# Feed-forward phase: transposing the third layer norm's rows for the next tile on VectorE, with the statistics and rstd schedule moved to match

A Trainium2 kernel in raw Bass, reviewed for correctness before it was run.

## The reference

~~~python
import numpy as np
import jax
import jax.numpy as jnp
def _softmax(x, axis=-1):
    return jax.nn.softmax(x, axis=axis)
def _gelu(x):
    return jax.nn.gelu(x, approximate=True)
def _silu(x):
    return jax.nn.silu(x)
def _sigmoid(x):
    return jax.nn.sigmoid(x)
def _layernorm(x, axis=-1, eps=1e-05):
    m = jnp.mean(x, axis=axis, keepdims=True)
    v = jnp.var(x, axis=axis, keepdims=True)
    return (x - m) / jnp.sqrt(v + eps)
def _scatter_add(tgt, idx, src, axis=0):
    return tgt.at[idx].add(src)
def _segment_sum(src, seg, n):
    return jax.ops.segment_sum(src, seg, n)
kernel_name = 'mk_decoder_preln_d1_seqx_r2_945b1c'
def setup_inputs(seed: int=0):
    np.random.seed(seed)
    _w = jnp.asarray
    def _rec_inputs():
        import jax
        import jax.numpy as jnp
        _rk = jax.random.key(seed)
        x = -0.0002928 + 1 * jax.random.normal(jax.random.fold_in(_rk, 1), (4, 1024, 512), jnp.float32)
        _lenS = 1024 - jax.random.randint(jax.random.fold_in(_rk, 7), (4,), 0, max(1, 1024 // 4) + 1, jnp.int32)
        _lenS2 = 64 - jax.random.randint(jax.random.fold_in(_rk, 8), (4,), 0, max(1, 64 // 4) + 1, jnp.int32)
        _ctx_1024P = jax.random.normal(jax.random.fold_in(_rk, 11), (4, 16, 512), jnp.float32)
        _ctx_1024c = jax.random.dirichlet(jax.random.fold_in(_rk, 511), 0.3 * jnp.ones((16,), jnp.float32), (4, 64))
        _ctx_1024t = jnp.einsum('bsk,bkd->bsd', _ctx_1024c, _ctx_1024P)
        _ctx_1024t = _ctx_1024t * jax.lax.rsqrt(jnp.mean(jnp.square(_ctx_1024t)) + 1e-12) * 0.953939
        ctx_1024 = -1.39393e-06 + 0.999914 * (_ctx_1024t + 0.3 * jax.random.normal(jax.random.fold_in(_rk, 611), (4, 64, 512), jnp.float32))
        _validS = jnp.arange(1024)[None, :] < _lenS[:, None]
        _validS2 = jnp.arange(64)[None, :] < _lenS2[:, None]
        _causal = jnp.tril(jnp.ones((1024, 1024), dtype=bool))
        mask_Bx1xSxS2_ik1 = jnp.where(jnp.broadcast_to(_validS2[:, None, None, :], (4, 1, 1024, 64)), 1, 0).astype(jnp.int32)
        return (x, ctx_1024, mask_Bx1xSxS2_ik1)
    x, ctx_1024, mask_Bx1xSxS2_ik1 = _rec_inputs()
    def _L0_attn_setup():
        import jax, jax.numpy as jnp
        import numpy as np
        B, S, E, H, BS = (4, 2048, 512, 512, 128)
        key = jax.random.key(seed)
        k1, k2, k3, k4 = jax.random.split(key, 4)
        x = jax.random.normal(k1, (B, S, E), dtype=jnp.float32)
        W_qkv = jax.random.normal(k2, (E, 3 * H), dtype=jnp.float32) * E ** (-0.5)
        W_out = jax.random.normal(k3, (H, H), dtype=jnp.float32) * H ** (-0.5)
        b_out = jax.random.normal(k4, (H,), dtype=jnp.float32) * 0.01
        return {'x': x, 'W_qkv': W_qkv, 'W_out': W_out, 'b_out': b_out}
    _L0_attn_all = _L0_attn_setup()
    _L0_attn_in = {k: v for k, v in _L0_attn_all.items() if k in ('W_qkv', 'W_out', 'b_out')}
    del _L0_attn_all
    def _L0_xattn_setup():
        import jax, jax.numpy as jnp
        import numpy as np
        HIDDEN = 512
        HEADS = 16
        HEAD_DIM = HIDDEN // HEADS
        SCALE = HEAD_DIM ** (-0.5)
        NEG_INF = -1000000000.0
        def _split_heads(x):
            B, S, _ = x.shape
            return x.reshape(B, S, HEADS, HEAD_DIM).transpose(0, 2, 1, 3)
        key = jax.random.key(seed)
        ks = jax.random.split(key, 12)
        B, Sq, Sk = (2, 1024, 1024)
        inp = {'query': jax.random.normal(ks[0], (B, Sq, HIDDEN), jnp.float32), 'key': jax.random.normal(ks[1], (B, Sk, HIDDEN), jnp.float32), 'value': jax.random.normal(ks[2], (B, Sk, HIDDEN), jnp.float32), 'mask': jax.random.randint(ks[3], (B, 1, Sq, Sk), 0, 2, jnp.int32), 'Wq': jax.random.normal(ks[4], (HIDDEN, HIDDEN), jnp.float32) * 0.02, 'bq': jax.random.normal(ks[5], (HIDDEN,), jnp.float32) * 0.02, 'Wk': jax.random.normal(ks[6], (HIDDEN, HIDDEN), jnp.float32) * 0.02, 'bk': jax.random.normal(ks[7], (HIDDEN,), jnp.float32) * 0.02, 'Wv': jax.random.normal(ks[8], (HIDDEN, HIDDEN), jnp.float32) * 0.02, 'bv': jax.random.normal(ks[9], (HIDDEN,), jnp.float32) * 0.02, 'Wo': jax.random.normal(ks[10], (HIDDEN, HIDDEN), jnp.float32) * 0.02}
        return inp
    _L0_xattn_all = _L0_xattn_setup()
    _L0_xattn_in = {k: v for k, v in _L0_xattn_all.items() if k in ('Wq', 'bq', 'Wk', 'bk', 'Wv', 'bv', 'Wo')}
    del _L0_xattn_all
    def _L0_ffn_setup():
        import jax, jax.numpy as jnp
        import numpy as np
        N_EMBD = 512
        N_STATE = 2048
        key = jax.random.key(seed)
        k_x, k_w1, k_b1, k_w2, k_b2 = jax.random.split(key, 5)
        x = jax.random.normal(k_x, (4, 1024, N_EMBD), dtype=jnp.float32)
        w1 = jax.random.normal(k_w1, (N_EMBD, N_STATE), dtype=jnp.float32) * (1.0 / np.sqrt(N_EMBD))
        b1 = jax.random.normal(k_b1, (N_STATE,), dtype=jnp.float32) * 0.02
        w2 = jax.random.normal(k_w2, (N_STATE, N_EMBD), dtype=jnp.float32) * (1.0 / np.sqrt(N_STATE))
        b2 = jax.random.normal(k_b2, (N_EMBD,), dtype=jnp.float32) * 0.02
        return {'x': x, 'w1': w1, 'b1': b1, 'w2': w2, 'b2': b2}
    _L0_ffn_all = _L0_ffn_setup()
    _L0_ffn_in = {k: v for k, v in _L0_ffn_all.items() if k in ('w1', 'b1', 'w2', 'b2')}
    del _L0_ffn_all
    return {'x': x, 'ctx_1024': ctx_1024, 'mask_Bx1xSxS2_ik1': mask_Bx1xSxS2_ik1, 'L0_attn_W_qkv': _L0_attn_in['W_qkv'], 'L0_attn_W_out': _L0_attn_in['W_out'], 'L0_attn_b_out': _L0_attn_in['b_out'], 'L0_xattn_Wq': _L0_xattn_in['Wq'], 'L0_xattn_bq': _L0_xattn_in['bq'], 'L0_xattn_Wk': _L0_xattn_in['Wk'], 'L0_xattn_bk': _L0_xattn_in['bk'], 'L0_xattn_Wv': _L0_xattn_in['Wv'], 'L0_xattn_bv': _L0_xattn_in['bv'], 'L0_xattn_Wo': _L0_xattn_in['Wo'], 'L0_ffn_w1': _L0_ffn_in['w1'], 'L0_ffn_b1': _L0_ffn_in['b1'], 'L0_ffn_w2': _L0_ffn_in['w2'], 'L0_ffn_b2': _L0_ffn_in['b2']}
def reference(x, ctx_1024, mask_Bx1xSxS2_ik1, L0_attn_W_qkv, L0_attn_W_out, L0_attn_b_out, L0_xattn_Wq, L0_xattn_bq, L0_xattn_Wk, L0_xattn_bk, L0_xattn_Wv, L0_xattn_bv, L0_xattn_Wo, L0_ffn_w1, L0_ffn_b1, L0_ffn_w2, L0_ffn_b2):
    import jax
    import jax.numpy as jnp
    def _L0_attn_ref(x, W_qkv, W_out, b_out):
        import jax, jax.numpy as jnp
        import numpy as np
        B, S, E, H, BS = (4, 2048, 512, 512, 128)
        b, s, e = x.shape
        h = W_out.shape[1]
        nb = s // BS
        qkv = x @ W_qkv
        q, k, v = jnp.split(qkv, 3, axis=-1)
        def blk(t):
            return t.reshape(b, nb, BS, h)
        scale = h ** (-0.5)
        scores = jnp.einsum('bnqd,bnkd->bnqk', blk(q), blk(k)) * scale
        causal = jnp.tril(jnp.ones((BS, BS), dtype=bool))
        scores = jnp.where(causal, scores, -jnp.inf)
        scores = scores - jnp.max(scores, axis=-1, keepdims=True)
        p = jnp.exp(scores)
        p = p / (jnp.sum(p, axis=-1, keepdims=True) + 1e-06)
        out = jnp.einsum('bnqk,bnkd->bnqd', p, blk(v)).reshape(b, s, h)
        return out @ W_out.T + b_out
    def _L0_xattn_ref(query, key, value, mask, Wq, bq, Wk, bk, Wv, bv, Wo):
        import jax, jax.numpy as jnp
        import numpy as np
        HIDDEN = 512
        HEADS = 16
        HEAD_DIM = HIDDEN // HEADS
        SCALE = HEAD_DIM ** (-0.5)
        NEG_INF = -1000000000.0
        def _split_heads(x):
            B, S, _ = x.shape
            return x.reshape(B, S, HEADS, HEAD_DIM).transpose(0, 2, 1, 3)
        B, Sq, _ = query.shape
        q = _split_heads(query @ Wq.T + bq)
        k = _split_heads(key @ Wk.T + bk)
        v = _split_heads(value @ Wv.T + bv)
        scores = jnp.einsum('bhqd,bhkd->bhqk', q, k) * SCALE
        scores = jnp.where(mask == 0, NEG_INF, scores)
        attn = jax.nn.silu(scores)
        out = jnp.einsum('bhqk,bhkd->bhqd', attn, v)
        out = out.transpose(0, 2, 1, 3).reshape(B, Sq, HIDDEN)
        return out @ Wo.T
    def _L0_ffn_ref(x, w1, b1, w2, b2):
        import jax, jax.numpy as jnp
        import numpy as np
        N_EMBD = 512
        N_STATE = 2048
        h = jax.nn.gelu(jnp.einsum('bse,eh->bsh', x, w1) + b1, approximate=False)
        return jnp.einsum('bsh,he->bse', h, w2) + b2
    x = x + _L0_attn_ref(_layernorm(x, axis=-1), L0_attn_W_qkv, L0_attn_W_out, L0_attn_b_out)
    x = x + _L0_xattn_ref(_layernorm(x, axis=-1), ctx_1024, ctx_1024, mask_Bx1xSxS2_ik1, L0_xattn_Wq, L0_xattn_bq, L0_xattn_Wk, L0_xattn_bk, L0_xattn_Wv, L0_xattn_bv, L0_xattn_Wo)
    x = x + _L0_ffn_ref(_layernorm(x, axis=-1), L0_ffn_w1, L0_ffn_b1, L0_ffn_w2, L0_ffn_b2)
    return x
_drawn_inputs = setup_inputs
def setup_inputs(seed=0):
    import zlib
    import numpy as np
    out = dict(_drawn_inputs(seed))
    spreads = {}
    factors = {'L0_attn_b_out': 6.182, 'L0_xattn_bq': 3.485, 'L0_ffn_b1': 5.32, 'L0_ffn_b2': 3.717}
    for name, (base, spread) in spreads.items():
        noise = np.random.default_rng([zlib.crc32(name.encode()), seed]).standard_normal(out[name].shape)
        drawn = base * np.exp(spread * noise) if base else spread * noise
        out[name] = jnp.asarray(drawn.astype(out[name].dtype))
    for name, factor in factors.items():
        out[name] = (out[name] * factor).astype(out[name].dtype)
    return out
~~~

## The kernel before

This version passed the check below.

Parts that the change does not touch are left out, as marked.

~~~python
import concourse.bass as bass
from concourse import mybir
from contextlib import ExitStack
P = 128
BATCH, SEQ, E = 4, 1024, 512
EC = E // P
TILE = 512
NB = TILE // P
TILES = BATCH * SEQ // TILE
TILES_PER_BATCH = SEQ // TILE
KEYS = 64
HEADS, HEAD_DIM = 16, 32
PAIRS = HEADS // 2
HEADS_PER_CHUNK = P // HEAD_DIM
FF = 2048
FC = FF // P
LN_EPS = 1e-5
DEN_EPS = 1e-6
SELF_SCALE = float(E) ** -0.5
CROSS_SCALE = float(HEAD_DIM) ** -0.5
MASKED = -3.0e38
WARM_UP = 9
STAGES = 3
VALUE_BANK = (1, 2, 3, 4)
SELF_BANK = (0, 7)
KEY_BANK = (3, 4)
SCORE_BANK = (0, 1, 2, 3, 5, 6, 7, 0)
OUT_BANK = (3, 4, 5, 1)
BLOCK_BANK = (6, 7, 0, 2)
PROJ_BANK = (3, 4, 5, 1)
LAST_SCORE_BANK = (0, 1, 2, 3, 5, 6, 7, 4)
LAST_OUT_BANK = (0, 1, 5, 6)
LAST_PROJ_BANK = (2, 3, 0, 1)
FIRST_BANK = (4, 5, 6, 7)
LN3_BANK = (7, 5, 6, 4)
def decoder_layer_program(nc, x, ctxT, mask, wqkvT, woutT, b_out, xwqT, bq, xwkT, bk, xwvT, bv, xwoT,
                          w1, b1, w2, b2, out):
    fp32, fp32r, i32 = mybir.dt.float32, mybir.dt.float32r, mybir.dt.int32
    ALU, ACT, AX = mybir.AluOpType, mybir.ActivationFunctionType, mybir.AxisListType
    def product(pe, out_ap, lhs, rhs, start, stop):
        pe.matmul(out_ap, lhs[1], rhs[0], start=start, stop=False)
        pe.matmul(out_ap, lhs[0], rhs[1], start=False, stop=False)
        return pe.matmul(out_ap, lhs[0], rhs[0], start=False, stop=stop)
    def f(ap):
        return ap.bitcast(fp32)
    def cols(n, width=P):
        return slice(n * width, (n + 1) * width)
    x_blocks = x.rearrange("b (n p) e -> (b n) p e", p=P)
    out_blocks = out.rearrange("b (n p) e -> (b n) p e", p=P)
    x2_dram = nc.dram_tensor("x2_dram", (TILES * NB, P, E), fp32).ap()
    keys_dram = nc.dram_tensor("keys_dram", (BATCH, P, EC * KEYS), fp32).ap()
    values_dram = nc.dram_tensor("values_dram", (BATCH, P, E), fp32).ap()
    whole = ExitStack()
    with whole:
        def names(stack):
            def sb(name, shape, dt=fp32):
                return stack.enter_context(nc.sbuf_tensor(name, shape, dt))
            def pair(name, shape):
                return sb(name + "_hi", shape, fp32r), sb(name + "_lo", shape, fp32r)
            def sem(name):
                return stack.enter_context(nc.semaphore(name))
            return sb, pair, sem
        def at(hl, *index):
            return tuple(part[(slice(None),) + index] for part in hl)
        sb, pair, sem = names(whole)
        bank = [whole.enter_context(nc.psum_tensor(f"bank{i}", [P, TILE], fp32)) for i in range(8)]
        ident = sb("ident", [P, P])
        resid = sb("resid", [P, 2, NB, E])
        zn = sb("zn", [P, NB, E])
        zT_parts = sb("zT", [P, 2, EC, TILE], fp32r)
        zT = zT_parts[:, 0, :, :], zT_parts[:, 1, :, :]
        w1_raw = sb("w1_raw", [P, STAGES, EC, P])
        w2_raw = sb("w2_raw", [P, STAGES, E])
        w1_parts = sb("w1_parts", [P, FC, 2, EC, P], fp32r)
        stats, stats1 = sb("stats", [P, NB, 6]), sb("stats1", [P, NB, 6])
        mv1, mv2, mv3 = sb("mv1", [P, NB, 2]), sb("mv2", [P, NB, 2]), sb("mv3", [P, NB, 2])
        ve1, ve2, ve3 = sb("ve1", [P, NB]), sb("ve2", [P, NB]), sb("ve3", [P, NB])
        rstd1, rstd2, rstd3 = sb("rstd1", [P, NB]), sb("rstd2", [P, NB]), sb("rstd3", [P, NB])
        minus_half = sb("minus_half", [P, NB])
        x_loaded = [sem(f"x_loaded{i}") for i in range(NB)]
# ... lines 81 to 84 left out
        w2_loaded = [sem(f"w2_loaded{i}") for i in range(STAGES)]
        ln1, ln2, ln3 = (tuple(sem(f"{n}_{what}") for what in ("stats", "mv", "ve", "rstd", "ready"))
                         for n in ("ln1", "ln2", "ln3"))
        z1_ready, z2_ready, z3_ready = ln1[4], ln2[4], ln3[4]
        z1T_done, z1T_hi, z1T_lo = sem("z1T_done"), sem("z1T_hi"), sem("z1T_lo")
        z2T_done, z2T_hi, z2T_lo = sem("z2T_done"), sem("z2T_hi"), sem("z2T_lo")
        z3T_done, z3T_hi, z3T_lo = sem("z3T_done"), sem("z3T_hi"), sem("z3T_lo")
        filled = sem("filled")
        def chunks(ap):
            return ap.rearrange("p (c t) -> p c t", c=EC)
        def norm_stats(dve, rows_of, mv, ln, t):
            for i in range(NB):
                dve.bn_stats(stats[:, i, :], rows_of(i)).then_inc(ln[0], 1)
            dve.wait_ge(ln[0], NB * t)
            dve.nop(nofuse=True)
            for i in range(NB):
                dve.bn_aggr(mv[:, i, :], stats[:, i, :]).then_inc(ln[1], 1)
        def norm_rstd(pool, mv, ve, rstd, ln, t):
            pool.wait_ge(ln[1], NB * (t + 1))
            pool.nop(nofuse=True)
            pool.tensor_scalar(ve[:, :], mv[:, :, 1], LN_EPS, None, ALU.add).then_inc(ln[2], 1)
            pool.wait_ge(ln[2], t + 1)
            pool.tensor_tensor(rstd[:, :], ve[:, :], minus_half[:, :], ALU.pow).then_inc(ln[3], 1)
        def norm_rows(dve, rows_of, mv, rstd, ln, t):
            dve.wait_ge(ln[3], t + 1)
            for i in range(NB):
                dve.tensor_scalar(zn[:, i, :], rows_of(i), mv[:, i, 0:1], rstd[:, i:i + 1],
                                  ALU.subtract, ALU.mult).then_inc(ln[4], 1)
        def transposed_rows(pe, ready, t, i, to_bank, done):
            pe.wait_ge(ready, NB * t + i + 1)
            for c in range(EC):
                last = pe.transpose(bank[to_bank][:, cols(c)], zn[:, i, cols(c)], ident[:, :])
            last.then_inc(done, 1)
        def transpose_high(act, i, from_bank, done, made, t):
            act.wait_ge(done, NB * t + i + 1)
            act.activation(zT[0][:, :, cols(i)], chunks(bank[from_bank][:, :]), ACT.Copy).then_inc(made, 1)
        def transpose_low(dve, i, from_bank, hi_made, made, t):
            dve.wait_ge(hi_made, NB * t + i + 1)
            dve.tensor_tensor(zT[1][:, :, cols(i)], chunks(bank[from_bank][:, :]), f(zT[0][:, :, cols(i)]),
                              ALU.subtract).then_inc(made, 1)
        def transposed_chunks(pe, t, first_bank):
            pe.wait_ge(z1_ready, NB * (t + 1))
            for c in range(EC):
                for i in range(NB):
                    last = pe.transpose(bank[first_bank + c][:, cols(i)], zn[:, i, cols(c)], ident[:, :])
                last.then_inc(z1T_done, 1)
        def chunk_high(act, t, c, first_bank):
            act.wait_ge(z1T_done, EC * t + c + 1)
            act.activation(zT[0][:, c, :], bank[first_bank + c][:, :], ACT.Copy).then_inc(z1T_hi, 1)
        def chunk_low(dve, t, c, first_bank):
            dve.wait_ge(z1T_hi, EC * t + c + 1)
            dve.tensor_tensor(zT[1][:, c, :], bank[first_bank + c][:, :], f(zT[0][:, c, :]), ALU.subtract
                              ).then_inc(z1T_lo, 1)
        def load_ff_weights(sp, c):
            s = c % STAGES
            sp.dma_start(w1_raw[:, s, :, :], w1[:, cols(c)].rearrange("(c p) n -> p c n", p=P)
                         ).then_inc(w1_loaded[s], 16)
            sp.dma_start(w2_raw[:, s, :], w2[cols(c), :]).then_inc(w2_loaded[s], 16)
        def w1_chunk(c, *k):
            return tuple(w1_parts[(slice(None), c, s) + k] for s in range(2))
        def w1_high(act, c):
            act.wait_ge(w1_loaded[c % STAGES], 16 * (c // STAGES + 1))
            act.activation(w1_chunk(c)[0], w1_raw[:, c % STAGES, :, :], ACT.Copy).then_inc(w1_hi, 1)
        def w1_low(dve, c):
            dve.wait_ge(w1_hi, c + 1)
# ... lines 150 to 154 left out
        with layer:
# ... lines 156 to 176 left out
            RAWS = 2 * NB
# ... lines 178 to 188 left out
            with setup:
                sb, pair, sem = names(setup)
                PARTS = 8
# ... lines 192 to 201 left out
                CHUNKS = [wqkvT[h * E + c * P:h * E + (c + 1) * P, :] for c in range(EC) for h in (0, 1)]
# ... lines 203 to 205 left out
                WO_CHUNK = len(CHUNKS) - EC
                WVO_CHUNK, VALUES_CHUNK = 2 * EC, 4 * EC
                SETUP_ONLY = 5 * EC
                TARGET = [at(part, n % PARTS) for n in range(SETUP_ONLY)]
                TARGET += [at(w, c) for w in (wk, wq, wo) for c in range(EC)]
                with nc.Block() as block:
# ... lines 212 to 228 left out
                    def _(act):
                        def split_high(n):
                            act.wait_ge(raw_loaded[n % RAWS], 16 * (n // RAWS + 1))
                            if PARTS <= n < SETUP_ONLY:
                                act.wait_ge(part_used, (n - PARTS) // 2 + 1)
                            act.activation(TARGET[n][0], raw(n), ACT.Copy).then_inc(split_hi, 1)
                        def evacuate_high(hl, banks, done, made):
                            act.wait_ge(done, 1)
                            for m in range(EC):
                                act.activation(hl[0][:, m, :], bank[banks + m][:, :], ACT.Copy).then_inc(made, 1)
                        for n in range(8):
                            split_high(n)
# ... lines 241 to 255 left out
                    def _(dve):
# ... lines 257 to 260 left out
                        def evacuate_low(hl, banks, hi, made):
                            for m in range(EC):
                                dve.wait_ge(hi, m + 1)
                                dve.tensor_tensor(hl[1][:, m, :], bank[banks + m][:, :], f(hl[0][:, m, :]),
                                                  ALU.subtract).then_inc(made, 1)
                        for n in range(8):
                            split_low(n)
                        for d in range(2):
                            dve.wait_ge(ctx_hi, d + 1)
                            dve.tensor_tensor(ctx2[1][:, :, :, d, :], ctx_raw[:, :, :, :],
                                              f(ctx2[0][:, :, :, d, :]), ALU.subtract).then_inc(ctx_lo, 1)
                        for n in range(8, 12):
                            split_low(n)
# ... lines 274 to 307 left out
                    def _(pe):
                        def fold(first_chunk, banks, done):
                            for c in range(EC):
                                n = first_chunk + 2 * c
                                pe.wait_ge(split_lo, n + 2)
                                for m in range(EC):
                                    last = product(pe, bank[banks + m][:, :], at(part, n % PARTS, cols(m)),
                                                   at(part, (n + 1) % PARTS), c == 0, c == EC - 1)
                                last.then_inc(part_used if c < EC - 1 else done, 1)
                                if c == EC - 1:
                                    pe.wait_ge(done, 1)
# ... lines 319 to 338 left out
            with both:
                sb, pair, sem = names(both)
                yv = pair("yv", [P, EC, TILE])
                HALVES = cols(0, P // 2), cols(1, P // 2)
# ... lines 343 to 365 left out
                BLOCKS, SECOND = [], []
# ... lines 367 to 394 left out
                with nc.Block() as block:
# ... lines 396 to 442 left out
                    def _(pool):
                        def silu_low(b, j):
                            pool.wait_ge(attn_full, PAIRS * b + j + 1)
                            pool.tensor_tensor(attn[1][:, j % 4, :], act_in[:, j % 3, :], f(attn[0][:, j % 4, :]),
                                               ALU.subtract).then_inc(attn_lo, 1)
                        def step(a, b, par):
                            if b is not None:
# ... lines 450 to 459 left out
                            else:
                                for c in range(EC):
                                    pool.tensor_tensor(wo[1][:, c, :], raw(WO_CHUNK + c), f(wo[0][:, c, :]),
                                                       ALU.subtract).then_inc(wo_lo, 1)
                            norm_rstd(pool, mv2, ve2, rstd2, ln2, a)
                        def last_step(b):
# ... lines 466 to 470 left out
                    def _(act):
                        def y_high(a, m):
                            act.wait_ge(y_done, EC * a + m + 1)
                            act.activation(yv[0][:, m, :], bank[4 + m][:, :], ACT.Copy).then_inc(y_hi, 1)
                        def v_high(a, i):
                            act.wait_ge(v_done, NB * a + i + 1)
                            act.activation(yv[0][:, i, :], bank[VALUE_BANK[i]][:, :], ACT.Copy).then_inc(v_hi, 1)
                        def o_high(b, m, banks=OUT_BANK):
                            act.wait_ge(o_done, EC * b + m + 1)
                            act.activation(qo[0][:, m, :], bank[banks[m]][:, :], ACT.Copy).then_inc(o_hi, 1)
                        def silu(b, j):
                            act.wait_ge(s2_masked, PAIRS * b + j + 1)
# ... lines 483 to 485 left out
                        def keys_high(b):
                            act.wait_ge(kv_loaded, 32 * (b + 1))
                            for hi, source in SECOND + [(hi, source) for (hi, _), source in BLOCKS]:
                                act.activation(hi, source, ACT.Copy).then_inc(kv_hi, 1)
                        def q_high(b, m):
                            act.wait_ge(q_done, EC * b + m + 1)
# ... lines 492 to 494 left out
                        def step(a, b, par):
# ... lines 496 to 520 left out
                            act.wait_ge(pT_done, a + 1)
                            act.activation(probT[0][:, :], bank[1][:, :], ACT.Copy).then_inc(pT_hi, 1)
                            if b is not None:
                                silu(b, 6)
# ... lines 525 to 561 left out
                    def _(dve):
                        def low(hl, m, from_bank, hi_made, made, value):
                            dve.wait_ge(hi_made, value)
                            dve.tensor_tensor(hl[1][:, m, :], bank[from_bank][:, :], f(hl[0][:, m, :]),
                                              ALU.subtract).then_inc(made, 1)
                        def v_low(a, i):
                            low(yv, i, VALUE_BANK[i], v_hi, v_lo, NB * a + i + 1)
                        def o_low(b, m, banks=OUT_BANK):
                            low(qo, m, banks[m], o_hi, o_lo, EC * b + m + 1)
                        def q_low(b, m):
                            for n, r in enumerate(HALVES):
                                dve.wait_ge(q_hi, 2 * (EC * b + m) + n + 1)
                                dve.scalar_tensor_tensor(qo[n][HALVES[1 - n], m, :], bank[m][r, :],
                                                         bq_col[r, m:m + 1], f(qo[n][r, m, :]), ALU.add,
                                                         ALU.subtract).then_inc(q_lo, 1)
                        def mask_scores(b, j, banks=SCORE_BANK):
                            dve.wait_ge(s2_done, PAIRS * b + j + 1)
# ... lines 579 to 588 left out
                        def start_step(b, mv, rstd, ln, t):
# ... lines 590 to 596 left out
                            for rows in (first(b), not first(b)):
# ... lines 598 to 600 left out
                                else:
                                    dve.wait_ge(kv_hi, len(SECOND + BLOCKS) * (b + 1))
                                    for (hi, lo), source in BLOCKS:
                                        dve.tensor_tensor(lo, source, f(hi), ALU.subtract).then_inc(kv_ready, 1)
                        def step(a, b, par):
                            if b is not None:
# ... lines 607 to 625 left out
                            dve.wait_ge(s1_masked, NB * (a + 1))
                            dve.reduce_max(nmax[:, :], prob[:, :, :], AX.X, negate=True).then_inc(s1_max, 1)
                            dve.wait_ge(s1_max, a + 1)
                            dve.tensor_scalar(nbias[:, :], nmax[:, :], SELF_SCALE, None, ALU.mult
# ... lines 630 to 710 left out
                    def _(pe):
# ... lines 712 to 717 left out
                        def cross_scores(m, banks=SCORE_BANK):
# ... lines 719 to 721 left out
                            for n in range(2):
                                pe.matmul(bank[banks[2 * m + n]][:, :], kb_hi[:, 2 * m + n, :], qo[n][:, m, :],
                                          start=False, stop=True).then_inc(s2_done, 1)
                        def cross_output(b, m, banks=OUT_BANK):
                            pe.wait_ge(attn_lo, PAIRS * b + 2 * m + 2)
# ... lines 727 to 742 left out
                        def step(a, b, par):
# ... lines 744 to 750 left out
                            for m, c in [(m, 0) for m in range(EC)] + [(m, c) for m in range(EC)
                                                                       for c in range(1, EC)]:
                                if c == 0:
                                    pe.wait_ge(z1T_lo, EC * a + m + 1)
                                last = product(pe, bank[4 + m][:, :], at(wqk, c, cols(m)), at(zT, c),
                                               c == 0, c == EC - 1)
                                if c == EC - 1:
# ... lines 758 to 762 left out
                            for i in range(NB):
                                for c in range(EC):
                                    pe.matmul(self_scores(i, slice(None)), yv[0][:, c, cols(i)],
                                              zT_parts[:, :, c, cols(i)], start=c == 0, stop=False)
                                    last = pe.matmul(self_scores(i, 1), yv[1][:, c, cols(i)],
                                                     zT[0][:, c, cols(i)], start=False, stop=c == EC - 1)
                                if i % 2 == 1:
                                    last.then_inc(s1_done, 1)
                            value_rows(1)
                            if b is not None:
# ... lines 773 to 776 left out
                                cross_scores(3)
                            else:
                                value_rows(2)
                                value_rows(3)
                            pe.wait_ge(prob_ready, NB * (a + 1))
                            pe.wait_ge(v_lo, NB * a + 1)
                            for i in range(NB):
                                last = pe.transpose(bank[1][:, cols(i)], prob[:, i, :], ident[:, :])
                            last.then_inc(pT_done, 1)
                            if b is not None:
# ... lines 787 to 792 left out
                            for i in range(NB):
                                pe.wait_ge(v_lo, NB * a + max(i, 1) + 1)
                                product(pe, bank[BLOCK_BANK[i]][:, :], at(probT, cols(i)), at(yv, i), True, True
                                        ).then_inc(pv_done, 1)
                            if b is not None:
# ... lines 798 to 801 left out
                                for i in range(3):
                                    for c in range(EC):
                                        if i == 0:
                                            pe.wait_ge(o_lo, EC * b + c + 1)
                                        output_share(i, c)
                            else:
                                for m in range(EC):
                                    for c in range(EC):
                                        last = product(pe, key_chunk(m), at(wk, c, cols(m)),
                                                       at(ctx2, c, slice(None), 0), c == 0, c == EC - 1)
                                    if m % 2 == 1:
# ... lines 813 to 818 left out
                        def last_step(b):
# ... lines 820 to 823 left out
                            queries(b, [3])
                            for i in range(NB):
                                transposed_rows(pe, z3_ready, 0, i, FIRST_BANK[i], z3T_done)
                            pe.wait_ge(q_lo, 2 * (EC * b + 4))
                            cross_scores(1, LAST_SCORE_BANK)
                            cross_output(b, 0, LAST_OUT_BANK)
                            pe.wait_ge(z3T_lo, 3)
                            cross_scores(2, LAST_SCORE_BANK)
                            pe.wait_ge(z3T_lo, 4)
                            cross_scores(3, LAST_SCORE_BANK)
                            pe.wait_ge(s2_masked, PAIRS * b + 4)
                            pe.wait_ge(o_lo, EC * b + 1)
                            output_share(0, 0, LAST_PROJ_BANK)
                            output_share(1, 0, LAST_PROJ_BANK)
                            cross_output(b, 1, LAST_OUT_BANK)
                            output_share(2, 0, LAST_PROJ_BANK)
                            pe.wait_ge(o_lo, EC * b + 2)
                            for i in range(3):
                                output_share(i, 1, LAST_PROJ_BANK)
                            output_share(3, 0, LAST_PROJ_BANK)
                            output_share(3, 1, LAST_PROJ_BANK)
                            cross_output(b, 2, LAST_OUT_BANK)
                            cross_output(b, 3, LAST_OUT_BANK)
                            for c in (2, 3):
                                pe.wait_ge(o_lo, EC * b + c + 1)
                                for i in range(NB):
                                    output_share(i, c, LAST_PROJ_BANK)
                        pipeline(pe, step, last_step)
        feed = ExitStack()
        with feed:
            sb, pair, sem = names(feed)
            w2p = pair("w2p", [P, FC, E])
            b1_col = sb("b1_col", [P, FC])
            b2_row = sb("b2_row", [P, E])
            hid = pair("hid", [P, 4, TILE])
            gelu_out = sb("gelu_out", [P, 2, TILE])
            out_stored = [sem(f"out_stored{i}") for i in range(NB)]
            b_loaded, x2_biased = sem("b_loaded"), sem("x2_biased")
            w2_hi, w2_lo = sem("w2_hi"), sem("w2_lo")
            up_done, hid_full, hid_lo, out_ready = sem("up_done"), sem("hid_full"), sem("hid_lo"), sem("out_ready")
            down_done, rows_done = sem("down_done"), sem("rows_done")
            DOWNS = FC - 1
            def feed_tiles(engine, step):
                step(0, True, 0)
                with engine.Fori(0, (TILES - 2) // 2) as n:
                    for u in range(2):
                        step(2 * n + u + 1, True, 1 - u)
                step(TILES - 1, False, 1)
            def splits_weights(t):
                return isinstance(t, int) and t == 0
            with nc.Block() as block:
                @block.sync
                def _(sp):
                    def step(t, more, par):
                        if splits_weights(t):
                            sp.dma_start(b1_col[:, :], b1).then_inc(b_loaded, 16)
                            sp.dma_start(b2_row[:, :], b2.partition_broadcast(P)).then_inc(b_loaded, 16)
                            for i in range(NB):
                                sp.dma_start(x2_dram[(TILES - 1) * NB + i, :, :], resid[:, (TILES - 1) % 2, i, :]
                                             ).then_inc(x2_stored[i], 16)
                            for i in range(NB):
                                sp.wait_ge(x2_stored[i], 16 * TILES)
                                load_x2(sp, 0, 0, i)
                            for c in range(STAGES, FC):
                                sp.wait_ge(w1_lo, c - STAGES + 1)
                                sp.wait_ge(w2_lo, c - STAGES + 1)
                                load_ff_weights(sp, c)
                                if c == 6:
                                    sp.wait_ge(x2_biased, NB)
                                    for i in range(NB):
                                        load_x2(sp, 1, 1, i)
                        elif more:
                            for i in range(NB):
                                sp.wait_ge(out_stored[i], 16 * t)
                                load_x2(sp, t + 1, 1 - par, i)
                        for i in range(NB):
                            sp.wait_ge(out_ready, NB * t + i + 1)
                            sp.dma_start(out_blocks[t * NB + i, :, :], resid[:, par, i, :]
                                         ).then_inc(out_stored[i], 16)
                    feed_tiles(sp, step)
                    for i in range(NB):
                        sp.wait_ge(out_stored[i], 16 * TILES)
                @block.gpsimd
                def _(pool):
                    def add_bias(t, slot):
                        pool.wait_ge(z3_ready, NB * (t + 1))
                        if splits_weights(t):
                            for i in range(NB):
                                pool.wait_ge(x2_loaded[i], 16)
                        for i in range(NB):
                            pool.tensor_tensor(resid[:, slot, i, :], resid[:, slot, i, :], b2_row[:, :], ALU.add
                                               ).then_inc(x2_biased, 1)
                    def split_w2(c):
                        s = c % STAGES
                        pool.wait_ge(w2_loaded[s], 16 * (c // STAGES + 1))
                        pool.tensor_copy(w2p[0][:, c, :], w2_raw[:, s, :]).then_inc(w2_hi, 1)
                        pool.wait_ge(w2_hi, c + 1)
                        pool.tensor_tensor(w2p[1][:, c, :], w2_raw[:, s, :], f(w2p[0][:, c, :]), ALU.subtract
                                           ).then_inc(w2_lo, 1)
                    def step(t, more, par):
                        if splits_weights(t):
                            for c in range(FC):
                                split_w2(c)
                                if c == 3:
                                    add_bias(0, 0)
                        if more:
                            norm_rstd(pool, mv3, ve3, rstd3, ln3, t + 1)
                            add_bias(t + 1, 1 - par)
                    pool.wait_ge(b_loaded, 32)
                    feed_tiles(pool, step)
                @block.scalar
                def _(act):
                    def step(t, more, par):
                        for c in range(FC):
                            if splits_weights(t) and c + 2 < FC:
                                w1_high(act, c + 2)
                            act.wait_ge(up_done, FC * t + c + 1)
                            if c >= 4:
                                act.wait_ge(down_done, DOWNS * t + c - 3)
                            act.activation(hid[0][:, c % 4, :], bank[4 + c % 3][:, :], ACT.Gelu,
                                           bias=b1_col[:, c:c + 1])
                            if c >= 2:
                                act.wait_ge(hid_lo, FC * t + c - 1)
                            act.activation(gelu_out[:, c % 2, :], bank[4 + c % 3][:, :], ACT.Gelu,
                                           bias=b1_col[:, c:c + 1]).then_inc(hid_full, 1)
                        if more:
                            for i in range(NB):
                                transpose_high(act, i, LN3_BANK[i], z3T_done, z3T_hi, t + 1)
                    act.wait_ge(b_loaded, 32)
                    feed_tiles(act, step)
                @block.vector
                def _(dve):
                    def step(t, more, par):
                        for c in range(FC):
                            if splits_weights(t) and c + 2 < FC:
                                w1_low(dve, c + 2)
                            if c == 8 and more:
                                for i in range(NB):
                                    dve.wait_ge(x2_loaded[i], 16 * (t + 2))
                                dve.nop(nofuse=True)
                                norm_stats(dve, lambda i: resid[:, 1 - par, i, :], mv3, ln3, t + 1)
                            if c == 12 and more:
                                dve.wait_ge(z3T_done, NB * (t + 1))
                                norm_rows(dve, lambda i: resid[:, 1 - par, i, :], mv3, rstd3, ln3, t + 1)
                            dve.wait_ge(hid_full, FC * t + c + 1)
                            dve.tensor_tensor(hid[1][:, c % 4, :], gelu_out[:, c % 2, :], f(hid[0][:, c % 4, :]),
                                              ALU.subtract).then_inc(hid_lo, 1)
                        if more:
                            for i in range(NB):
                                transpose_low(dve, i, LN3_BANK[i], z3T_hi, z3T_lo, t + 1)
                        dve.wait_ge(x2_biased, NB * (t + 1))
                        for i in range(NB):
                            dve.wait_ge(rows_done, NB * t + i + 1)
                            dve.tensor_tensor(resid[:, par, i, :], bank[i][:, :], resid[:, par, i, :], ALU.add
                                              ).then_inc(out_ready, 1)
                    feed_tiles(dve, step)
                @block.tensor
                def _(pe):
                    def up(t, c):
                        if splits_weights(t):
                            pe.wait_ge(w1_lo, c + 1)
                        if c >= 3:
                            pe.wait_ge(hid_full, FC * t + c - 2)
                        for k in range(EC):
                            last = product(pe, bank[4 + c % 3][:, :], w1_chunk(c, k), at(zT, k),
                                           k == 0, k == EC - 1)
                        last.then_inc(up_done, 1)
                    def down(t, c):
                        if splits_weights(t):
                            pe.wait_ge(w2_lo, c + 1)
                        pe.wait_ge(hid_lo, FC * t + c + 1)
                        if c == 0 and not splits_weights(t):
                            pe.wait_ge(out_ready, NB * t)
                        for i in range(NB):
                            last = product(pe, bank[i][:, :], at(hid, c % 4, cols(i)), at(w2p, c),
                                           c == 0, c == FC - 1)
                            if c == FC - 1:
                                last.then_inc(rows_done, 1)
                        if c < FC - 1:
                            last.then_inc(down_done, 1)
                    def next_rows(t, i):
                        transposed_rows(pe, z3_ready, t + 1, i, LN3_BANK[i], z3T_done)
                    def step(t, more, par):
                        pe.wait_ge(z3T_lo, NB * (t + 1))
                        for c in range(FC):
                            up(t, c)
                            if c >= 2:
                                down(t, c - 2)
                        if more:
                            next_rows(t, 0)
                            pe.wait_ge(hid_full, FC * t + FC - 2)
                            next_rows(t, 1)
                            pe.wait_ge(hid_full, FC * t + FC - 1)
                            next_rows(t, 2)
                        down(t, FC - 2)
                        if more:
                            pe.wait_ge(hid_full, FC * (t + 1))
                            next_rows(t, 3)
                        down(t, FC - 1)
                    feed_tiles(pe, step)
def kernel(x, ctx_1024, mask_Bx1xSxS2_ik1, L0_attn_W_qkv, L0_attn_W_out, L0_attn_b_out, L0_xattn_Wq, L0_xattn_bq,
           L0_xattn_Wk, L0_xattn_bk, L0_xattn_Wv, L0_xattn_bv, L0_xattn_Wo, L0_ffn_w1, L0_ffn_b1, L0_ffn_w2,
           L0_ffn_b2):
    import numpy as np
    import concourse.bacc as bacc
    from concourse.bass_utils import run_bass_kernel_spmd
    def columns(v):
        return np.asarray(v).reshape(-1, P).T
    mask_tiles = np.asarray(mask_Bx1xSxS2_ik1).reshape(TILES, TILE, KEYS).transpose(0, 2, 1)
    laid_out = {
        "x": x, "ctxT": np.asarray(ctx_1024).transpose(2, 0, 1), "mask": mask_tiles,
        "wqkvT": np.asarray(L0_attn_W_qkv).T, "woutT": np.asarray(L0_attn_W_out).T, "b_out": L0_attn_b_out,
        "xwqT": np.asarray(L0_xattn_Wq).T, "bq": columns(L0_xattn_bq),
        "xwkT": np.asarray(L0_xattn_Wk).T, "bk": columns(L0_xattn_bk),
        "xwvT": np.asarray(L0_xattn_Wv).T, "bv": L0_xattn_bv, "xwoT": np.asarray(L0_xattn_Wo).T,
        "w1": L0_ffn_w1, "b1": columns(L0_ffn_b1), "w2": L0_ffn_w2, "b2": L0_ffn_b2,
    }
    nc = bacc.Bacc("TRN2", target_bir_lowering=False, num_devices=1)
    arrays, args = {}, []
    for name, value in laid_out.items():
        a = np.ascontiguousarray(value)
        arrays[f"in_{name}"] = a
        args.append(nc.dram_tensor(f"in_{name}", a.shape, mybir.dt.from_np(a.dtype), kind="ExternalInput").ap())
    args.append(nc.dram_tensor("out_dram", (BATCH, SEQ, E), mybir.dt.float32, kind="ExternalOutput").ap())
    decoder_layer_program(nc, *args)
    result = run_bass_kernel_spmd(nc, [arrays], core_ids=[0])
    return result.results[0]["out_dram"]
~~~

## The change

The change takes the transposes of the next tile's normalised rows off TensorE, so that the matmul stream of the feed-forward phase runs without interruption between tiles. VectorE turns the rows in sixteen 32-partition strips, two per feed-forward chunk from chunk 8 on, into a new SBUF buffer `z3_cols`. ScalarE and VectorE then split that buffer into the high and low fp32r parts in `zT`. Statistics and rstd are computed earlier so the rows are ready by chunk 8, and the DMA scratch is reduced to make room for the buffer.

~~~diff
--- before.py
+++ after.py
@@ -20,8 +20,9 @@
 CROSS_SCALE = float(HEAD_DIM) ** -0.5
 MASKED = -3.0e38
 WARM_UP = 9
 STAGES = 3
+SQUARE = 32
 VALUE_BANK = (1, 2, 3, 4)
 SELF_BANK = (0, 7)
 KEY_BANK = (3, 4)
 SCORE_BANK = (0, 1, 2, 3, 5, 6, 7, 0)
@@ -31,9 +32,8 @@
 LAST_SCORE_BANK = (0, 1, 2, 3, 5, 6, 7, 4)
 LAST_OUT_BANK = (0, 1, 5, 6)
 LAST_PROJ_BANK = (2, 3, 0, 1)
 FIRST_BANK = (4, 5, 6, 7)
-LN3_BANK = (7, 5, 6, 4)
 def decoder_layer_program(nc, x, ctxT, mask, wqkvT, woutT, b_out, xwqT, bq, xwkT, bk, xwvT, bv, xwoT,
                           w1, b1, w2, b2, out):
     fp32, fp32r, i32 = mybir.dt.float32, mybir.dt.float32r, mybir.dt.int32
     ALU, ACT, AX = mybir.AluOpType, mybir.ActivationFunctionType, mybir.AxisListType
@@ -856,14 +856,24 @@
             b1_col = sb("b1_col", [P, FC])
             b2_row = sb("b2_row", [P, E])
             hid = pair("hid", [P, 4, TILE])
             gelu_out = sb("gelu_out", [P, 2, TILE])
+            z3_cols = sb("z3_cols", [P, EC, TILE])
             out_stored = [sem(f"out_stored{i}") for i in range(NB)]
             b_loaded, x2_biased = sem("b_loaded"), sem("x2_biased")
             w2_hi, w2_lo = sem("w2_hi"), sem("w2_lo")
             up_done, hid_full, hid_lo, out_ready = sem("up_done"), sem("hid_full"), sem("hid_lo"), sem("out_ready")
             down_done, rows_done = sem("down_done"), sem("rows_done")
+            z3_turned = sem("z3_turned")
             DOWNS = FC - 1
+            QUADS = P // SQUARE
+            TURNS = QUADS * QUADS
+            FIRST_TURN, TURNS_AT_ONCE = 8, 2
+            def squares(n):
+                row, col = divmod(n, QUADS)
+                taken = zn[cols(row, SQUARE), :, :].rearrange("p i (c q f) -> p i c q f", c=EC, q=QUADS)
+                put = z3_cols[cols(col, SQUARE), :, :].rearrange("p c (i q t) -> p i c q t", i=NB, q=QUADS)
+                return put[:, :, :, row, :], taken[:, :, :, col, :]
             def feed_tiles(engine, step):
                 step(0, True, 0)
                 with engine.Fori(0, (TILES - 2) // 2) as n:
                     for u in range(2):
@@ -925,10 +935,13 @@
                             for c in range(FC):
                                 split_w2(c)
                                 if c == 3:
                                     add_bias(0, 0)
+                                if c == FIRST_TURN:
+                                    norm_rstd(pool, mv3, ve3, rstd3, ln3, 1)
+                        elif more:
+                            norm_rstd(pool, mv3, ve3, rstd3, ln3, t + 1)
                         if more:
-                            norm_rstd(pool, mv3, ve3, rstd3, ln3, t + 1)
                             add_bias(t + 1, 1 - par)
                     pool.wait_ge(b_loaded, 32)
                     feed_tiles(pool, step)
                 @block.scalar
@@ -946,32 +959,43 @@
                                 act.wait_ge(hid_lo, FC * t + c - 1)
                             act.activation(gelu_out[:, c % 2, :], bank[4 + c % 3][:, :], ACT.Gelu,
                                            bias=b1_col[:, c:c + 1]).then_inc(hid_full, 1)
                         if more:
-                            for i in range(NB):
-                                transpose_high(act, i, LN3_BANK[i], z3T_done, z3T_hi, t + 1)
+                            act.wait_ge(z3_turned, TURNS * (t + 1))
+                            for c in range(EC):
+                                act.activation(zT[0][:, c, :], z3_cols[:, c, :], ACT.Copy).then_inc(z3T_hi, 1)
                     act.wait_ge(b_loaded, 32)
                     feed_tiles(act, step)
                 @block.vector
                 def _(dve):
                     def step(t, more, par):
                         for c in range(FC):
                             if splits_weights(t) and c + 2 < FC:
                                 w1_low(dve, c + 2)
-                            if c == 8 and more:
+                            if c == (6 if splits_weights(t) else 4) and more:
                                 for i in range(NB):
                                     dve.wait_ge(x2_loaded[i], 16 * (t + 2))
                                 dve.nop(nofuse=True)
                                 norm_stats(dve, lambda i: resid[:, 1 - par, i, :], mv3, ln3, t + 1)
-                            if c == 12 and more:
-                                dve.wait_ge(z3T_done, NB * (t + 1))
+                            if c == FIRST_TURN and more:
+                                if splits_weights(t):
+                                    dve.wait_ge(z3T_done, NB)
                                 norm_rows(dve, lambda i: resid[:, 1 - par, i, :], mv3, rstd3, ln3, t + 1)
+                                dve.wait_ge(z3_ready, NB * (t + 2))
+                                dve.wait_ge(z3T_hi, NB * (t + 1))
+                                dve.nop(nofuse=True)
+                            if c >= FIRST_TURN and more:
+                                for n in range(TURNS_AT_ONCE):
+                                    dve.transpose(*squares(TURNS_AT_ONCE * (c - FIRST_TURN) + n)
+                                                  ).then_inc(z3_turned, 1)
                             dve.wait_ge(hid_full, FC * t + c + 1)
                             dve.tensor_tensor(hid[1][:, c % 4, :], gelu_out[:, c % 2, :], f(hid[0][:, c % 4, :]),
                                               ALU.subtract).then_inc(hid_lo, 1)
                         if more:
-                            for i in range(NB):
-                                transpose_low(dve, i, LN3_BANK[i], z3T_hi, z3T_lo, t + 1)
+                            for c in range(EC):
+                                dve.wait_ge(z3T_hi, EC * (t + 1) + c + 1)
+                                dve.tensor_tensor(zT[1][:, c, :], z3_cols[:, c, :], f(zT[0][:, c, :]), ALU.subtract
+                                                  ).then_inc(z3T_lo, 1)
                         dve.wait_ge(x2_biased, NB * (t + 1))
                         for i in range(NB):
                             dve.wait_ge(rows_done, NB * t + i + 1)
                             dve.tensor_tensor(resid[:, par, i, :], bank[i][:, :], resid[:, par, i, :], ALU.add
@@ -1000,26 +1024,15 @@
                             if c == FC - 1:
                                 last.then_inc(rows_done, 1)
                         if c < FC - 1:
                             last.then_inc(down_done, 1)
-                    def next_rows(t, i):
-                        transposed_rows(pe, z3_ready, t + 1, i, LN3_BANK[i], z3T_done)
                     def step(t, more, par):
                         pe.wait_ge(z3T_lo, NB * (t + 1))
                         for c in range(FC):
                             up(t, c)
                             if c >= 2:
                                 down(t, c - 2)
-                        if more:
-                            next_rows(t, 0)
-                            pe.wait_ge(hid_full, FC * t + FC - 2)
-                            next_rows(t, 1)
-                            pe.wait_ge(hid_full, FC * t + FC - 1)
-                            next_rows(t, 2)
                         down(t, FC - 2)
-                        if more:
-                            pe.wait_ge(hid_full, FC * (t + 1))
-                            next_rows(t, 3)
                         down(t, FC - 1)
                     feed_tiles(pe, step)
 def kernel(x, ctx_1024, mask_Bx1xSxS2_ik1, L0_attn_W_qkv, L0_attn_W_out, L0_attn_b_out, L0_xattn_Wq, L0_xattn_bq,
            L0_xattn_Wk, L0_xattn_bk, L0_xattn_Wv, L0_xattn_bv, L0_xattn_Wo, L0_ffn_w1, L0_ffn_b1, L0_ffn_w2,
@@ -1037,9 +1050,9 @@
         "xwkT": np.asarray(L0_xattn_Wk).T, "bk": columns(L0_xattn_bk),
         "xwvT": np.asarray(L0_xattn_Wv).T, "bv": L0_xattn_bv, "xwoT": np.asarray(L0_xattn_Wo).T,
         "w1": L0_ffn_w1, "b1": columns(L0_ffn_b1), "w2": L0_ffn_w2, "b2": L0_ffn_b2,
     }
-    nc = bacc.Bacc("TRN2", target_bir_lowering=False, num_devices=1)
+    nc = bacc.Bacc("TRN2", target_bir_lowering=False, num_devices=1, dynamic_dma_scratch_size=4096)
     arrays, args = {}, []
     for name, value in laid_out.items():
         a = np.ascontiguousarray(value)
         arrays[f"in_{name}"] = a
~~~

## The check

The check is the build for the chip, then a run in the instruction-level simulator with its race detector on. The run must end, and the outputs must be finite and agree with the reference within bounds. The ways it can end:

A. it passes
B. a data race: two accesses to the same memory (SBUF, PSUM or DRAM) that nothing orders, a PSUM bank conflict among them
C. a semaphore race: a wait that different increments can meet, or an increment or clear that is not ordered with a wait and can change what the wait sees
D. deadlock or hang: instructions wait on each other for ever, whether the build finds the cycle, the simulator stops, or the run times out
E. NaN or inf turns up in an output or on the way
F. wrong values: finite, but they differ from the reference by more than the check allows
G. a read of memory that was never written or still holds another tile's data, or an access out of bounds
H. the build refuses the kernel: no space, an operand or instruction that the hardware rules do not allow, or a check of the builder such as low-precision accumulation
I. the chip stops the program with an error

## The review, before the run

**Indices.** `squares(n)` reads `zn[row*32+t, i, c*128+col*32+f]` and writes `z3_cols[col*32+f, c, i*128+row*32+t]`. That is the layout the old `transpose_high` gave `zT`. Source and destination are both [32, 4, 4, 32], and every innermost run is one 32-wide block. The Trainium skill's page on VectorE states that its transpose works on 32×32 blocks, which is all this needs. n = 0..15 covers every (row, col), so no byte of `z3_cols` is left unwritten.

**`zn`.**
- At t = 0, PE's tile-0 reads are closed by `dve.wait_ge(z3T_done, NB)`. Later trips have no PE reader.
- The read after `norm_rows` is closed by `dve.wait_ge(z3_ready, NB * (t + 2))`. The semaphore holds 4 from tile 0 and gains 4 per step.
- The overwrite in the next step follows the turns through `z3_turned`, ACT, `z3T_hi` and DVE's low-part wait.

**`z3_cols`.**
- ACT reads after `z3_turned >= 16*(t+1)`. Eight chunks times two turns is 16 per step.
- The next step's overwrite waits `z3T_hi >= NB*(t+1)`, which is all of the previous step's ACT reads. At t = 0 the 4 comes from the last attention step.
- DVE's own low reads come earlier through `z3T_lo`, PE's `up`, `up_done`, ACT and `hid_full`.

**`zT`.** ACT writes it after its wait for `up_done` at chunk 15, so every `up(t, ·)` has read it. DVE waits `EC*(t+1)+c+1`, which is 5..8 at t = 0. `z3T_lo` still gains 4 per step, matching PE's `NB*(t+1)`.

**PSUM.** `up(t+1, 0..2)` has no `hid_full` wait, and the removed code had waited on `FC*(t+1)`. The final `down` still waits `hid_lo >= FC*t+16`. DVE raises that only after `hid_full`, so banks 4–6 are free. Bank 7 is now idle; banks 0–3 keep `out_ready` and `rows_done`.

**Deadlock at t = 0.**
- DVE at c = 6 first needs w1 chunk 8. SP loads it once `w1_lo` and `w2_lo` reach 6.
- DVE then needs the second x2 load, which SP issues at its c = 6 after `x2_biased`. Pool supplies that after chunk 3.
- Pool stops after `split_w2(8)` for the mv of tile 1. By then `w2_lo` is 9, so SP can load through chunk 11.
- DVE raises the mv at c = 6, before it waits for rstd at c = 8. There is no cycle.

**Deadlock at t ≥ 1.** DVE at c = 4 waits for a load that depends on the store of tile t−1. Its rows were finished at the end of the previous DVE step. This can only stall.

**Resid.** Pool adds the bias to tile t+1 after `z3_ready`, so both DVE reads of that slot are over. Its final addition still waits `x2_biased`.

**Semaphore order.** `z3_turned` and `z3T_hi` each have one incrementing engine in this block. Each next round of increments comes after the previous wait through the other semaphore. `ln3` rounds alternate DVE and Pool as before.

**Space.** Persistent buffers take about 119.7 KB per partition. The feed buffers take about 96.3 KB with the new 8 KB, for a total near 216.0 KB. The 224 KiB partition less 16 KiB scratch is about 212,800 bytes, too small. With 4 KiB scratch it is about 225,100 bytes, so it fits. The DMAs shown come from the sync queue, which does not use that scratch.

**Numerics.** A transpose moves values unchanged and the high/low split is the same. The two SBUF inputs of each subtraction both start at partition 0.

**Least trust.** The place is `dve.transpose(*squares(...))`: fp32, three free dimensions, and source and destination in different quadrants. Next is the smaller scratch, if omitted code issues DMAs from GpSimd.

Chances: A 82%, B 4%, C 2%, D 2%, E 0.5%, F 3%, G 1%, H 5%, I 0.5%.

Forecast: A

## The result

The version passed the check. It also gave the right result on a Trainium2 chip.

## An earlier try

An earlier version of this change deadlocked:

~~~text
DeadlockException: Deadlock detected!
simulate(): machine quiescent with 39 timeline(s) still parked — deadlock:
  core 0 I-3999: parked on SemWait { wait: SyncWait { sync_type: semaphore, id: 116, ant_name: Some("w1_lo"), wait_mode: sem_ge_imm, wait_value: Some(12), wait_reg: None }, receive_overhead_ns: 0 }
  core 0 I-4222: parked on SemWait { wait: SyncWait { sync_type: semaphore, id: 119, ant_name: Some("w2_loaded2"), wait_mode: sem_ge_imm, wait_value: Some(80), wait_reg: None }, receive_overhead_ns: 35 }
  core 0 I-4224: parked on DeviceAcquire { device: Engine { engine: Pool, component: WAIT_STAGE }, role: OTHER, parts: DeviceParts { mask: 65535, mode: 0 } }
  core 0 I-4226: parked on DeviceAcquire { device: Engine { engine: Pool, component: WAIT_STAGE }, role: OTHER, parts: DeviceParts { mask: 65535, mode: 0 } }
  core 0 I-4228: parked on DeviceAcquire { device: Engine { engine: Pool, component: WAIT_STAGE }, role: OTHER, parts: DeviceParts { mask: 65535, mode: 0 } }
  core 0 I-4230: parked on DeviceAcquire { device: Engine { engine: Pool, component: WAIT_STAGE }, role: OTHER, parts: DeviceParts { mask: 65535, mode: 0 } }
[cut]
~~~

From that version to this one:

~~~diff
--- before.py
+++ after.py
@@ -930,20 +930,23 @@
                         pool.wait_ge(w2_hi, c + 1)
                         pool.tensor_tensor(w2p[1][:, c, :], w2_raw[:, s, :], f(w2p[0][:, c, :]), ALU.subtract
                                            ).then_inc(w2_lo, 1)
                     def step(t, more, par):
                         if splits_weights(t):
                             for c in range(FC):
                                 split_w2(c)
                                 if c == 3:
                                     add_bias(0, 0)
+                                if c == FIRST_TURN:
+                                    norm_rstd(pool, mv3, ve3, rstd3, ln3, 1)
+                        elif more:
+                            norm_rstd(pool, mv3, ve3, rstd3, ln3, t + 1)
                         if more:
-                            norm_rstd(pool, mv3, ve3, rstd3, ln3, t + 1)
                             add_bias(t + 1, 1 - par)
                     pool.wait_ge(b_loaded, 32)
                     feed_tiles(pool, step)
                 @block.scalar
                 def _(act):
                     def step(t, more, par):
                         for c in range(FC):
                             if splits_weights(t) and c + 2 < FC:
                                 w1_high(act, c + 2)
~~~

## Which parts matter

Each of these was run through the same check:

- the change without its part at lines 960 to 968 (from `if c == 8 and more:`) of the kernel before: deadlocked ("DeadlockException: Deadlock detected! / simulate(): machine quiescent with 48 timeline(s) still parked — deadlock: /   core 0 I-4007: parked on SemWait { wait: SyncWait { sync_type: semaphore, id: 222, ant_name: Some("out_ready"), wait_mode: sem_ge_imm, wait_value: Some(1), wait_reg: None }, receive_overhead_ns: 0 }")

## Why

**Pool's place in step 0.** The earlier try and this version differ only here. Both have VectorE enter `norm_rows(...)` at `FIRST_TURN`, chunk 8, where `dve.wait_ge(ln[3], t + 1)` asks for the rstd of tile 1.

In the earlier try Pool reached `norm_rstd` only after the whole `split_w2` loop. The printed waits fit one cycle:

- At chunk 8 VectorE has issued `w1_low(dve, c + 2)` up to chunk 10, so `w1_lo` can be at most 11. It waits there for rstd.
- SP, at its load of chunk 14, waits on `sp.wait_ge(w1_lo, c - STAGES + 1)`, which is 12. The message prints `w1_lo` with value 12.
- Pool, in `split_w2(14)`, waits on slot 14 % 3 = 2 for 16 * (14 // 3 + 1) = 80. The message prints `w2_loaded2` with value 80.
- The twelfth `w1_lo` comes from VectorE at chunk 9, later in its code than the rstd wait. `norm_rstd` comes later in Pool's code than the wait for chunk 14.

So VectorE waited for Pool, Pool for SP, and SP for VectorE. The passing version calls `norm_rstd(pool, mv3, ve3, rstd3, ln3, 1)` after `split_w2(8)`.

Chunk 8's load needs both counts at 6. VectorE's work up to chunk 8 needs w1 chunk 10, whose load needs both at 8. Pool has given 9 by then.

The kernel before did not have the cycle. Its `norm_rows` stood at chunk 12, and VectorE raises the 13 that chunk 15's load needs at chunk 10.

By the counts, any place from after `split_w2(5)` to after `split_w2(13)` would do. After `split_w2(4)`, Pool would hold `w2_lo` at 5 while VectorE's chunk 6 needs the load of w1 chunk 8, which needs 6. None of these other places was run.

**The turns and their reader.** ScalarE waits `act.wait_ge(z3_turned, TURNS * (t + 1))`. Eight chunks of two turns give 16 a step.

The run with the old VectorE lines issues no turn, so nothing raises that semaphore. VectorE then waits for `z3T_hi` before its final rows, and the printed parked wait is `out_ready` at 1, the first store's wait in step 0. That run shows that the block is needed as a whole. It does not test each line or the new place of the statistics.

**Reuse of `z3_cols` and `zn`.** Before new turns, `dve.wait_ge(z3T_hi, NB * (t + 1))` closes ScalarE's reads from the step before. `dve.wait_ge(z3_ready, NB * (t + 2))` puts all four row writes before the turns that read them. The Trainium skill's page on VectorE perf modes says that the drain between VectorE instructions does not make a read after a write safe, so this wait is needed. Dropping either wait was not run.

The next `norm_rows` follows the last turns through `z3_turned`, ScalarE and `z3T_hi`.

**PSUM after the removed waits.** Three of the `next_rows` calls had stood behind waits on `hid_full`. The removal of those waits is covered by `pe.wait_ge(hid_lo, FC * t + c + 1)` in the last `down`. VectorE raises that count only after ScalarE's last `hid_full`, so banks 4 to 6 are free for the next step's `up`.

**Space.** The visible buffers come to about 216,000 bytes per partition. 224 KiB less 16 KiB leaves about 212,800 bytes; with `dynamic_dma_scratch_size=4096` there are about 225,100. The build without the smaller scratch was not run.

## On a chip

A simulator pass alone leaves open whether sixteen fp32 strip transposes, twelve of them with source and destination in different quadrants, behave the same in silicon. The skill's VectorE page ties its hang to an instruction with two SBUF tensor inputs in different quadrants, and a transpose has one. Here the reported Trainium2 run also gave the right result, which settles it for that run only.

## The review in hindsight

The forecast of A was right. The deciding step was the deadlock trace of step 0: "Pool stops after `split_w2(8)` for the mv of tile 1. By then `w2_lo` is 9, so SP can load through chunk 11." Together with "DVE raises the mv at c = 6, before it waits for rstd at c = 8", it covers the place where the earlier try hung.

There is one gap. The review gave least trust to `dve.transpose(*squares(...))` and second least to the smaller scratch. The place where the earlier try had failed was the position of Pool's `norm_rstd` among the weight splits. The trace showed that the chosen position works, but never asked which positions fail. Counting `w1_lo` at VectorE's chunk 8 gives 11, while chunk 14's load asks for 12. That would have shown that leaving the call after the loop closes a cycle.

## What to carry to other kernels

When a wait moves earlier in one engine's loop, count what that engine has not yet signalled at the new place, and check that the producer needs none of it before it can answer. A streaming buffer with few slots ties engines together through the loader, so the cycle may run over a third queue, as it did here through SP and `w1_lo`. When a transpose or copy moves to another engine, check that every wait on the old path has a producer on the new one.
